# Spectral half reworked: packed mode-mixing matmuls, on-chip relayout by DMA, both image pairs processed together in the inverse transforms

A Trainium2 kernel in Tile, reviewed for correctness before it was run.

## The reference

~~~python
import numpy as np
import jax
import jax.numpy as jnp
def _softmax(x, axis=-1):
    return jax.nn.softmax(x, axis=axis)
def _gelu(x):
    return jax.nn.gelu(x, approximate=True)
def _silu(x):
    return jax.nn.silu(x)
def _sigmoid(x):
    return jax.nn.sigmoid(x)
def _layernorm(x, axis=-1, eps=1e-5):
    m = jnp.mean(x, axis=axis, keepdims=True)
    v = jnp.var(x, axis=axis, keepdims=True)
    return (x - m) / jnp.sqrt(v + eps)
def _scatter_add(tgt, idx, src, axis=0):
    return tgt.at[idx].add(src)
def _segment_sum(src, seg, n):
    return jax.ops.segment_sum(src, seg, n)
kernel_name = 'mk_conv_preact_d2_conv_nchw64_e1c7c7'
def setup_inputs(seed: int = 0):
    np.random.seed(seed)
    _w = jnp.asarray
    def _rec_inputs():
        import jax
        import jax.numpy as jnp
        _gk = jax.random.key(seed)
        x = -0.0006537 + 1.001 * jax.random.normal(jax.random.fold_in(_gk, 1), (4, 64, 96, 96), jnp.float32)
        return x
    x = _rec_inputs()
    def _L0_conv_setup():
        import jax, jax.numpy as jnp
        import numpy as np
        key = jax.random.key(seed)
        ks = jax.random.split(key, 10)
        B, C, H, W = (4, 64, 96, 96)
        C8 = C // 8
        R = C // 16
        s = 0.05
        return {'x': jax.random.normal(ks[0], (B, C, H, W), dtype=jnp.float32), 'wq': jax.random.normal(ks[1], (C8, C), dtype=jnp.float32) * s, 'bq': jnp.zeros((C8,), dtype=jnp.float32), 'wk': jax.random.normal(ks[2], (C8, C), dtype=jnp.float32) * s, 'bk': jnp.zeros((C8,), dtype=jnp.float32), 'wv': jax.random.normal(ks[3], (C, C), dtype=jnp.float32) * s, 'bv': jnp.zeros((C,), dtype=jnp.float32), 'ca_w1': jax.random.normal(ks[4], (R, C), dtype=jnp.float32) * s, 'ca_w2': jax.random.normal(ks[5], (C, R), dtype=jnp.float32) * s}
    _L0_conv_all = _L0_conv_setup()
    _L0_conv_in = {k: v for k, v in _L0_conv_all.items() if k in ('wq', 'bq', 'wk', 'bk', 'wv', 'bv', 'ca_w1', 'ca_w2', )}
    del _L0_conv_all
    def _L1_conv_setup():
        import jax, jax.numpy as jnp
        import numpy as np
        key = jax.random.key(seed)
        ks = jax.random.split(key, 5)
        B, C_in, C_out, H, W, k = (16, 64, 64, 256, 256, 16)
        scale = 1.0 / (C_in * C_out)
        return {'u': jax.random.normal(ks[0], (B, C_in, H, W), dtype=jnp.float32), 'W_pos_re': scale * jax.random.normal(ks[1], (C_in, C_out, k, k), dtype=jnp.float32), 'W_pos_im': scale * jax.random.normal(ks[2], (C_in, C_out, k, k), dtype=jnp.float32), 'W_neg_re': scale * jax.random.normal(ks[3], (C_in, C_out, k, k), dtype=jnp.float32), 'W_neg_im': scale * jax.random.normal(ks[4], (C_in, C_out, k, k), dtype=jnp.float32)}
    _L1_conv_all = _L1_conv_setup()
    _L1_conv_in = {k: v for k, v in _L1_conv_all.items() if k in ('W_pos_re', 'W_pos_im', 'W_neg_re', 'W_neg_im', )}
    del _L1_conv_all
    return {
        "x": x,
        "L0_conv_wq": _L0_conv_in["wq"],
        "L0_conv_bq": _L0_conv_in["bq"],
        "L0_conv_wk": _L0_conv_in["wk"],
        "L0_conv_bk": _L0_conv_in["bk"],
        "L0_conv_wv": _L0_conv_in["wv"],
        "L0_conv_bv": _L0_conv_in["bv"],
        "L0_conv_ca_w1": _L0_conv_in["ca_w1"],
        "L0_conv_ca_w2": _L0_conv_in["ca_w2"],
        "L1_conv_W_pos_re": _L1_conv_in["W_pos_re"],
        "L1_conv_W_pos_im": _L1_conv_in["W_pos_im"],
        "L1_conv_W_neg_re": _L1_conv_in["W_neg_re"],
        "L1_conv_W_neg_im": _L1_conv_in["W_neg_im"],
    }
def reference(x, L0_conv_wq, L0_conv_bq, L0_conv_wk, L0_conv_bk, L0_conv_wv, L0_conv_bv, L0_conv_ca_w1, L0_conv_ca_w2, L1_conv_W_pos_re, L1_conv_W_pos_im, L1_conv_W_neg_re, L1_conv_W_neg_im):
    import jax
    import jax.numpy as jnp
    def _L0_conv_ref(x, wq, bq, wk, bk, wv, bv, ca_w1, ca_w2):
        import jax, jax.numpy as jnp
        import numpy as np
        B, C, H, W = x.shape
        N = H * W
        q = jnp.einsum('bchw,oc->bohw', x, wq) + bq[None, :, None, None]
        k = jnp.einsum('bchw,oc->bohw', x, wk) + bk[None, :, None, None]
        v = jnp.einsum('bchw,oc->bohw', x, wv) + bv[None, :, None, None]
        Q = q.reshape(B, -1, N)
        K = k.reshape(B, -1, N)
        V = v.reshape(B, C, N)
        energy = jnp.einsum('bcn,bcm->bnm', Q, K)
        att = jax.nn.sigmoid(energy)
        out = jnp.einsum('bcm,bnm->bcn', V, att).reshape(B, C, H, W)
        out = out + x
        avg = out.mean(axis=(2, 3))
        mx = out.max(axis=(2, 3))
        def mlp(f):
            h = jax.nn.relu(jnp.einsum('bc,rc->br', f, ca_w1))
            return jnp.einsum('br,cr->bc', h, ca_w2)
        scale = jax.nn.sigmoid(mlp(avg) + mlp(mx))
        return out * scale[:, :, None, None]
    def _L1_conv_ref(u, W_pos_re, W_pos_im, W_neg_re, W_neg_im):
        import jax, jax.numpy as jnp
        import numpy as np
        B, C_in, H, W = u.shape
        C_out = W_pos_re.shape[1]
        k = W_pos_re.shape[2]
        W_half = W // 2 + 1
        k_h = min(k, H // 2)
        k_w = min(k, W_half)
        R_pos = (W_pos_re + 1j * W_pos_im)[:, :, :k_h, :k_w]
        R_neg = (W_neg_re + 1j * W_neg_im)[:, :, :k_h, :k_w]
        u_hat = jnp.fft.rfft2(u, norm='ortho')
        top = jnp.einsum('bchw,cohw->bohw', u_hat[:, :, :k_h, :k_w], R_pos)
        bot = jnp.einsum('bchw,cohw->bohw', u_hat[:, :, H - k_h:, :k_w], R_neg)
        v_hat = jnp.zeros((B, C_out, H, W_half), dtype=u_hat.dtype)
        v_hat = v_hat.at[:, :, :k_h, :k_w].set(top)
        v_hat = v_hat.at[:, :, H - k_h:, :k_w].set(bot)
        return jnp.fft.irfft2(v_hat, s=(H, W), norm='ortho')
    def _gn(v, G=32, eps=1e-5):
        B_, C_, H_, W_ = v.shape
        g = v.reshape(B_, G, C_ // G, H_, W_)
        m = jnp.mean(g, axis=(2, 3, 4), keepdims=True)
        s = jnp.var(g, axis=(2, 3, 4), keepdims=True)
        return ((g - m) / jnp.sqrt(s + eps)).reshape(v.shape)
    def _ln_c(v, eps=1e-6):
        m = jnp.mean(v, axis=1, keepdims=True)
        s = jnp.var(v, axis=1, keepdims=True)
        return (v - m) / jnp.sqrt(s + eps)
    def _ln_t(v, eps=1e-5):
        m = jnp.mean(v, axis=-1, keepdims=True)
        s = jnp.var(v, axis=-1, keepdims=True)
        return (v - m) / jnp.sqrt(s + eps)
    def _to_tokens(v):
        B_, C_, H_, W_ = v.shape
        return v.reshape(B_, C_, H_ * W_).transpose(0, 2, 1)
    def _from_tokens(t, like):
        B_, C_, H_, W_ = like.shape
        return t.transpose(0, 2, 1).reshape(B_, C_, H_, W_)
    x = x + _L0_conv_ref(_gn(x), L0_conv_wq, L0_conv_bq, L0_conv_wk, L0_conv_bk, L0_conv_wv, L0_conv_bv, L0_conv_ca_w1, L0_conv_ca_w2)
    x = x + _L1_conv_ref(_gn(x), L1_conv_W_pos_re, L1_conv_W_pos_im, L1_conv_W_neg_re, L1_conv_W_neg_im)
    return x
~~~

## The kernel before

This version passed the check below.

~~~python
from contextlib import ExitStack
import concourse.bass as bass
import concourse.tile as tile
from concourse import mybir
from concourse.masks import make_identity
from concourse._compat import with_exitstack
F32 = mybir.dt.float32
F32R = mybir.dt.float32r
AF = mybir.ActivationFunctionType
ALU = mybir.AluOpType
AX = mybir.AxisListType
PSUM = bass.MemoryType.PSUM
P = 128
B, C, H, W = 4, 64, 96, 96
N = H * W
NPAIR = B // 2
C8 = C // 8
R = C // 16
KW = 16
KH = 32
NB = 512
NBLK = N // NB
NCH = N // P
BURST = 6
PART = 3
WKH = 2
GN_EPS = 1e-5
@with_exitstack
def tile_kernel(ctx: ExitStack, tc: tile.TileContext, x, wqT, bq, wkT, bk, wvT, bv,
                w1T, w2T, spec, fw, fh, gh, gw, pairavg, low, out):
    nc = tc.nc
    xf = x.rearrange("b c h w -> (b c) (h w)")
    outf = out.rearrange("b c h w -> (b c) (h w)")
    const = ctx.enter_context(tc.tile_pool(name="const", bufs=1))
    xpool = ctx.enter_context(tc.tile_pool(name="xpool", bufs=1))
    small = ctx.enter_context(tc.tile_pool(name="small", bufs=2))
    xs = []
    for p in range(NPAIR):
        xt = xpool.tile([P, N], F32, tag=f"x{p}", name=f"x{p}")
        for s in range(4):
            cols = bass.ts(s, N // 4)
            nc.sync.dma_start(xt[:, cols], xf[bass.ts(p, P), cols])
        xs.append(xt)
    ident = const.tile([P, P], F32, tag="ident", name="ident")
    make_identity(nc, ident)
    pav = const.tile([P, P], F32, tag="pav", name="pav")
    nc.scalar.dma_start(pav, pairavg)
    nhalf = const.tile([P, 1], F32, tag="nhalf", name="nhalf")
    nc.vector.memset(nhalf, -0.5)
    def rep_weights(wT, bias, name):
        wt = const.tile([P, P], F32, tag=name, name=name)
        bt = const.tile([P, 1], F32, tag=name + "b", name=name + "b")
        nc.vector.memset(wt, 0.0)
        nc.vector.memset(bt, 0.0)
        for r in range(4):
            b = r % 2
            for g in range(4):
                o = 32 * r + 8 * g
                nc.scalar.dma_start(wt[b * C:(b + 1) * C, o:o + C8], wT)
                nc.scalar.dma_start(bt[o:o + C8, :], bias)
        return wt, bt
    wq_sb, bq_sb = rep_weights(wqT, bq, "wq")
    wk_sb, bk_sb = rep_weights(wkT, bk, "wk")
    low_sb = const.tile([P, 2], F32, tag="low", name="low_sb")
    nc.scalar.dma_start(low_sb, low)
    wv_sb = const.tile([P, P], F32, tag="wv", name="wv")
    w1_sb = const.tile([P, 2 * R], F32, tag="w1", name="w1")
    w2_sb = const.tile([2 * R, P], F32, tag="w2", name="w2")
    bv_sb = const.tile([P, 2, C], F32, tag="bv", name="bv")
    nc.vector.memset(wv_sb, 0.0)
    nc.vector.memset(w1_sb, 0.0)
    nc.vector.memset(w2_sb, 0.0)
    for b in range(2):
        nc.scalar.dma_start(wv_sb[b * C:(b + 1) * C, b * C:(b + 1) * C], wvT)
        nc.scalar.dma_start(w1_sb[b * C:(b + 1) * C, b * R:(b + 1) * R], w1T)
        nc.scalar.dma_start(w2_sb[b * R:(b + 1) * R, b * C:(b + 1) * C], w2T)
        nc.scalar.dma_start(bv_sb[:, b, :], bv.to_broadcast([P, C]))
    fw_sb = const.tile([W, 3 * KW], F32, tag="fw", name="fw_sb")
    fh_sb = const.tile([H, 2, 3 * KH], F32, tag="fh", name="fh_sb")
    gh_sb = const.tile([2 * KH, H], F32, tag="gh", name="gh_sb")
    gw_sb = const.tile([2 * KW, W], F32, tag="gw", name="gw_sb")
    nc.scalar.dma_start(fw_sb, fw)
    nc.scalar.dma_start(fh_sb, fh)
    nc.scalar.dma_start(gh_sb, gh)
    nc.scalar.dma_start(gw_sb, gw)
    turn = [0]
    def evacuate(dst, src):
        turn[0] ^= 1
        if turn[0]:
            nc.vector.tensor_copy(dst, src)
        else:
            nc.scalar.copy(dst, src)
    def bn(stats, xt, s):
        nc.vector.bn_stats(stats[:, s, :], xt[:, bass.ts(s, NB)])
    def group_stats(stats, pool, tag, name):
        mv = small.tile([P, 2], F32, tag="mv", name=f"mv_{name}")
        nc.vector.bn_aggr(mv, stats.rearrange("p s k -> p (s k)"))
        pm = pool.tile([P, NB], F32, tag=tag, name=f"pm_{name}")
        nc.tensor.matmul(pm[:, 0:1], pav, mv[:, 0:1], start=True, stop=True)
        mr = small.tile([P, 2], F32, tag="mr", name=f"mr_{name}")
        nc.vector.tensor_copy(mr[:, 0:1], pm[:, 0:1])
        d = small.tile([P, 1], F32, tag="d", name=f"d_{name}")
        nc.vector.tensor_tensor(d, mv[:, 0:1], mr[:, 0:1], ALU.subtract)
        t = small.tile([P, 1], F32, tag="t", name=f"t_{name}")
        nc.vector.scalar_tensor_tensor(t, d, d, mv[:, 1:2], ALU.mult, ALU.add)
        pv = pool.tile([P, NB], F32, tag=tag, name=f"pv_{name}")
        nc.tensor.matmul(pv[:, 0:1], pav, t, start=True, stop=True)
        ve = small.tile([P, 1], F32, tag="ve", name=f"ve_{name}")
        nc.vector.tensor_scalar(ve, pv[:, 0:1], GN_EPS, None, ALU.add)
        nc.gpsimd.tensor_tensor(mr[:, 1:2], ve, nhalf, ALU.pow)
        return mr
    def normalize(dst, src, mr):
        nc.vector.tensor_scalar(dst, src, mr[:, 0:1], mr[:, 1:2], ALU.subtract, ALU.mult)
    stats1 = []
    with tc.tile_pool(name="xn", bufs=1) as xnp, \
            tc.tile_pool(name="kv", bufs=1) as kvp, \
            tc.tile_pool(name="q", bufs=2) as qp, \
            tc.tile_pool(name="att", bufs=2) as attp, \
            tc.tile_pool(name="ps_s", bufs=1, space=PSUM) as ps_s, \
            tc.tile_pool(name="ps_a", bufs=2, space=PSUM) as ps_a:
        eb = [ps_s.tile([P, PART, NB], F32, tag=f"e{i}", name=f"e{i}") for i in range(2)]
        def halves(src, bias, name):
            u = qp.tile([P, NB], F32, tag="full", name=f"full_{name}")
            h = qp.tile([P, NB], F32R, tag="high", name=f"high_{name}")
            nc.vector.tensor_scalar(u, src, bias, None, ALU.add)
            nc.vector.tensor_copy(h, u)
            return u, h
        def low_or_high(dst, u, h, is_low):
            nc.vector.scalar_tensor_tensor(dst, h.bitcast(F32), is_low, u, ALU.mult, ALU.add)
        for p in range(NPAIR):
            xt = xs[p]
            stats = small.tile([P, NBLK, 6], F32, tag="stats", name=f"stats0_{p}")
            for s in range(NBLK):
                bn(stats, xt, s)
            mr = group_stats(stats, ps_a, "a", f"l0_{p}")
            xn = xnp.tile([P, N], F32, tag="xn", name=f"xn_{p}")
            kT = kvp.tile([P, NCH // 2, P], F32R, tag="kT", name=f"kT_{p}")
            vT = kvp.tile([P, NCH, P], F32, tag="vT", name=f"vT_{p}")
            for s in range(NBLK):
                cols = bass.ts(s, NB)
                normalize(xn[:, cols], xt[:, cols], mr)
                pp = eb[s % 2]
                nc.tensor.matmul(pp[:, 0, :], wk_sb, xn[:, cols], start=True, stop=True)
                for i in range(4):
                    j = 4 * s + i
                    nc.tensor.matmul(pp[:, 1, bass.ts(i, P)], xn[:, bass.ts(j, P)], wv_sb,
                                     start=True, stop=True)
                ku, kh = halves(pp[:, 0, :], bk_sb, f"k_{p}_{s}")
                for e in range(2):
                    rows = slice(64 * e, 64 * e + 64)
                    of_e = [t[rows, :].rearrange("p (a e m) -> p a e m", e=2, m=P)[:, :, e, :]
                            for t in (ku, kh)]
                    low_or_high(kT[rows, 2 * s:2 * s + 2, :], *of_e, low_sb[rows, 1:2])
                nc.vector.tensor_tensor(
                    vT[:, 4 * s:4 * s + 4, :],
                    pp[:, 1, :].rearrange("p (i m) -> p i m", m=P),
                    bv_sb.rearrange("p b c -> p (b c)").unsqueeze(1).to_broadcast([P, 4, P]),
                    ALU.add)
            sums = small.tile([P, NBLK], F32, tag="sums", name=f"sums_{p}")
            maxs = small.tile([P, NBLK], F32, tag="maxs", name=f"maxs_{p}")
            def project_q(n):
                pq = ps_a.tile([P, NB], F32, tag="a", name=f"pq_{p}_{n}")
                nc.tensor.matmul(pq, wq_sb, xn[:, bass.ts(n, NB)], start=True, stop=True)
                qu, qh = halves(pq, bq_sb, f"q_{p}_{n}")
                q = qp.tile([P, NB], F32R, tag="q", name=f"q_{p}_{n}")
                low_or_high(q, qu, qh, low_sb[:, 0:1])
                return q
            def energies(n, g, q):
                for i in range(BURST):
                    t = BURST * g + i
                    r = 32 * (t % 4)
                    nc.tensor.matmul(eb[i // PART][:, i % PART, :], kT[r:r + 32, t // 4, :],
                                     q[r:r + 32, :], start=True, stop=True)
                at = attp.tile([P, BURST, NB], F32, tag="att", name=f"at_{p}_{n}_{g}")
                for h in range(BURST // PART):
                    nc.scalar.activation(at[:, bass.ts(h, PART), :], eb[h], AF.Sigmoid)
                return at
            def values(acc, g, at):
                for i in range(BURST):
                    j, b = (BURST * g + i) // 2, i % 2
                    half = slice(b * C, (b + 1) * C)
                    nc.tensor.matmul(acc[half, :], vT[:, j, half], at[:, i, :],
                                     start=(j == 0), stop=(j == NCH - 1))
            bursts = 2 * NCH // BURST
            q = project_q(0)
            at = energies(0, 0, q)
            for n in range(NBLK):
                acc = ps_a.tile([P, NB], F32, tag="a", name=f"acc_{p}_{n}")
                for g in range(bursts):
                    nxt = None
                    if g + 1 < bursts:
                        nxt = energies(n, g + 1, q)
                    elif n + 1 < NBLK:
                        q = qn
                        nxt = energies(n + 1, 0, q)
                    values(acc, g, at)
                    at = nxt
                    if g == bursts - 4 and n + 1 < NBLK:
                        qn = project_q(n + 1)
                blk = xn[:, bass.ts(n, NB)]
                nc.vector.scalar_tensor_tensor(blk, acc, 1.0, blk, ALU.mult, ALU.add,
                                               accum_out=sums[:, n:n + 1])
                nc.vector.tensor_reduce(maxs[:, n:n + 1], blk, AX.X, ALU.max)
            f = small.tile([P, 2], F32, tag="f", name=f"f_{p}")
            tot = small.tile([P, 1], F32, tag="tot", name=f"tot_{p}")
            nc.vector.tensor_reduce(tot, sums, AX.X, ALU.add)
            nc.vector.tensor_scalar(f[:, 0:1], tot, 1.0 / N, None, ALU.mult)
            nc.vector.tensor_reduce(f[:, 1:2], maxs, AX.X, ALU.max)
            ph = ps_a.tile([P, NB], F32, tag="a", name=f"ph_{p}")
            nc.tensor.matmul(ph[:2 * R, 0:2], w1_sb, f, start=True, stop=True)
            hid = small.tile([2 * R, 2], F32, tag="hid", name=f"hid_{p}")
            nc.vector.tensor_scalar(hid, ph[:2 * R, 0:2], 0.0, None, ALU.max)
            pg = ps_a.tile([P, NB], F32, tag="a", name=f"pg_{p}")
            nc.tensor.matmul(pg[:, 0:2], w2_sb, hid, start=True, stop=True)
            gsum = small.tile([P, 1], F32, tag="gsum", name=f"gsum_{p}")
            nc.vector.tensor_reduce(gsum, pg[:, 0:2], AX.X, ALU.add)
            gate = small.tile([P, 1], F32, tag="gate", name=f"gate_{p}")
            nc.scalar.activation(gate, gsum, AF.Sigmoid)
            stats = const.tile([P, NBLK, 6], F32, tag=f"stats1_{p}", name=f"stats1_{p}")
            for s in range(NBLK):
                cols = bass.ts(s, NB)
                nc.vector.scalar_tensor_tensor(xt[:, cols], xn[:, cols], gate, xt[:, cols],
                                               ALU.mult, ALU.add)
                bn(stats, xt, s)
            stats1.append(stats)
    with tc.tile_pool(name="big", bufs=1) as big, \
            tc.tile_pool(name="wspec", bufs=3) as wp, \
            tc.tile_pool(name="strip", bufs=3) as sp, \
            tc.tile_pool(name="ps1", bufs=8, space=PSUM) as ps:
        def bank(name):
            return ps.tile([P, NB], F32, tag="b", name=name)
        u = big.tile([P, KH, KW, 3, B], F32, tag="u", name="u")
        for p in range(NPAIR):
            mr = group_stats(stats1[p], ps, "b", f"l1_{p}")
            xT = big.tile([W, H, P], F32, tag="t48", name=f"xT_{p}")
            for g in range(H // 4):
                strip = sp.tile([P, 4, W], F32, tag="strip", name=f"strip_{p}_{g}")
                normalize(strip.rearrange("p h w -> p (h w)"),
                          xs[p][:, bass.ts(g, 4 * W)], mr)
                pt = bank(f"pt_{p}_{g}")
                for i in range(4):
                    nc.tensor.transpose(pt[:W, bass.ts(i, P)], strip[:, i, :], ident)
                evacuate(xT[:, 4 * g:4 * g + 4, :],
                         pt[:W, :].rearrange("w (h m) -> w h m", m=P))
            a = big.tile([H, 2, KW, 3, C], F32, tag="t24", name=f"a_{p}")
            for g in range(P // 8):
                pa = bank(f"pa_{p}_{g}")
                for i in range(8):
                    nc.tensor.matmul(pa[:H, bass.ts(i, 3 * KW)], xT[:, :, 8 * g + i], fw_sb,
                                     start=True, stop=True)
                b, c0 = 8 * g // C, 8 * g % C
                evacuate(a[:, b, :, :, c0:c0 + 8].rearrange("h k s c -> h c s k"),
                         pa[:H, :8 * 3 * KW].rearrange("h (c s k) -> h c s k", s=3, k=KW))
            for b in range(2):
                for g in range(KW // 4):
                    pu = bank(f"pu_{p}_{b}_{g}")
                    for i in range(4):
                        kw = 4 * g + i
                        o = pu[:, bass.ts(i, 3 * KH)]
                        nc.tensor.matmul(
                            o, a[:, b, kw, 1:3, :].rearrange("h s c -> h (s c)"),
                            fh_sb[:, 0, :], start=True, stop=False)
                        nc.tensor.matmul(
                            o, a[:, b, kw, 0:2, :].rearrange("h s c -> h (s c)"),
                            fh_sb[:, 1, :], start=False, stop=True)
                    evacuate(
                        u[:, :, 4 * g:4 * g + 4, :, 2 * p + b].rearrange("q h k s -> q k s h"),
                        pu[:, :4 * 3 * KH].rearrange("q (k s h) -> q k s h", s=3, h=KH))
        v = big.tile([C, B, KW, 3, KH], F32, tag="t24", name="v")
        for g in range(KH // WKH):
            wt = wp.tile([P, WKH, KW, C], F32, tag="wt", name=f"wt_{g}")
            nc.sync.dma_start(wt.rearrange("q h k o -> q (h k o)"), spec[g])
            for i in range(WKH):
                kh = WKH * g + i
                pv = bank(f"pv_{kh}")
                for kw in range(KW):
                    nc.tensor.matmul(pv[:C, bass.ts(kw, 3 * B)], wt[:, i, kw, :],
                                     u[:, kh, kw, :, :].rearrange("q s b -> q (s b)"),
                                     start=True, stop=True)
                evacuate(v[:, :, :, :, kh].rearrange("o b k s -> o k s b"),
                         pv[:C, :KW * 3 * B].rearrange("o (k s b) -> o k s b", s=3, b=B))
        for p in range(NPAIR):
            vt = big.tile([2 * KH, 2, 2, KW, C], F32, tag="u", name=f"vt_{p}")
            for b in range(2):
                for e in range(2):
                    for g in range(KW // 8):
                        pt = bank(f"pvt_{p}_{b}_{e}_{g}")
                        for i in range(8):
                            nc.tensor.transpose(
                                pt[:2 * KH, bass.ts(i, C)],
                                v[:, 2 * p + b, 8 * g + i, 1 - e:3 - e, :]
                                .rearrange("o s h -> o (s h)"),
                                ident[:C, :C])
                        evacuate(vt[:, b, e, 8 * g:8 * g + 8, :],
                                 pt[:2 * KH, :].rearrange("q (k o) -> q k o", o=C))
            z = big.tile([2 * KW, H, P], F32, tag="t48", name=f"z_{p}")
            for g in range(P // 4):
                pz = bank(f"pz_{p}_{g}")
                for i in range(4):
                    b, o = (4 * g + i) // C, (4 * g + i) % C
                    nc.tensor.matmul(pz[:2 * KW, bass.ts(i, H)],
                                     vt[:, b, :, :, o].rearrange("q e k -> q (e k)"), gh_sb,
                                     start=True, stop=True)
                evacuate(z[:, :, 4 * g:4 * g + 4].rearrange("q h m -> q m h"),
                         pz[:2 * KW, :4 * H].rearrange("q (m h) -> q m h", h=H))
            for g in range(H // 4):
                py = bank(f"py_{p}_{g}")
                for i in range(4):
                    nc.tensor.matmul(py[:, bass.ts(i, W)], z[:, 4 * g + i, :], gw_sb,
                                     start=True, stop=True)
                cols = bass.ts(g, 4 * W)
                nc.vector.tensor_tensor(xs[p][:, cols], py[:, :4 * W], xs[p][:, cols], ALU.add)
                if g % 4 == 3:
                    cols = bass.ts(g // 4, 16 * W)
                    nc.sync.dma_start(outf[bass.ts(p, P), cols], xs[p][:, cols])
def _constants():
    import numpy as np
    kh = np.r_[0:KH // 2, H - KH // 2:H]
    kw = np.arange(KW)
    tw = 2 * np.pi * ((np.arange(W)[:, None] * kw) % W) / W
    th = 2 * np.pi * ((np.arange(H)[:, None] * kh) % H) / H
    cw, sw, ch, sh = np.cos(tw), np.sin(tw), np.cos(th), np.sin(th)
    ortho = 1.0 / np.sqrt(H * W)
    fw = np.concatenate([-sw, cw, sw], 1) * ortho
    fh = np.stack([np.concatenate([-sh, ch, sh], 1), np.concatenate([ch, sh, -ch], 1)], 1)
    gh = np.concatenate([ch.T, sh.T], 0)
    twice = np.where(kw == 0, 1.0, 2.0)[:, None] * ortho
    gw = np.concatenate([twice * cw.T, -twice * sw.T], 0)
    pairavg = np.kron(np.eye(P // 2), np.full((2, 2), 0.5))
    row = np.arange(P)
    low = -np.stack([row // 8 % 2, row // 16 % 2], 1)
    named = {"fw": fw, "fh": fh, "gh": gh, "gw": gw, "pairavg": pairavg, "low": low}
    return {k: np.ascontiguousarray(a, dtype=np.float32) for k, a in named.items()}
def kernel(**inputs):
    import numpy as np
    import concourse.bacc as bacc
    from concourse.bass_utils import run_bass_kernel_spmd
    given = {k: np.asarray(a) for k, a in inputs.items()}
    l0 = {k[len("L0_conv_"):]: a for k, a in given.items() if k.startswith("L0_conv_")}
    rows = [np.stack([given[f"L1_conv_W_{s}_re"], given[f"L1_conv_W_{s}_im"]])
            .transpose(3, 0, 1, 4, 2) for s in ("pos", "neg")]
    spec = np.concatenate(rows).reshape(KH // WKH, WKH, P, KW, C).transpose(0, 2, 1, 3, 4)
    sent = {
        "x": given["x"],
        "wqT": l0["wq"].T, "bq": l0["bq"].reshape(C8, 1),
        "wkT": l0["wk"].T, "bk": l0["bk"].reshape(C8, 1),
        "wvT": l0["wv"].T, "bv": l0["bv"].reshape(1, C),
        "w1T": l0["ca_w1"].T, "w2T": l0["ca_w2"].T,
        "spec": spec.reshape(KH // WKH, P, WKH * KW * C),
        **_constants(),
    }
    nc = bacc.Bacc("TRN2", target_bir_lowering=False, num_devices=1)
    arrays, args = {}, []
    for name, a in sent.items():
        arrays[f"in_{name}_dram"] = np.ascontiguousarray(a)
        args.append(nc.dram_tensor(f"in_{name}_dram", a.shape, mybir.dt.from_np(a.dtype),
                                   kind="ExternalInput").ap())
    args.append(nc.dram_tensor("out_0_dram", (B, C, H, W), F32, kind="ExternalOutput").ap())
    with tile.TileContext(nc) as tc:
        tile_kernel(tc, *args)
    r = run_bass_kernel_spmd(nc, [arrays], core_ids=[0])
    return r.results[0]["out_0_dram"]
~~~

## The change

The change speeds up the Fourier layer by filling the PE array. The mode-mixing step makes the spectrum the stationary operand, padded to 32 columns, so four `kh` rows occupy four 32-partition column groups of one bank. Small DMAs then scatter the result into `vt`, replacing the PE transposes. Both inverse transforms run on replicated `gh_sb` and `gw_sb`, so the two pairs and the two image halves work in different parts of the array, and deeper weight buffering keeps the loads ahead.

~~~diff
--- before.py
+++ after.py
@@ -22,9 +22,9 @@
 NBLK = N // NB
 NCH = N // P
 BURST = 6
 PART = 3
-WKH = 2
+UPAD = 32 - 3 * B
 GN_EPS = 1e-5
 @with_exitstack
 def tile_kernel(ctx: ExitStack, tc: tile.TileContext, x, wqT, bq, wkT, bk, wvT, bv,
                 w1T, w2T, spec, fw, fh, gh, gw, pairavg, low, out):
@@ -76,14 +76,16 @@
         nc.scalar.dma_start(w2_sb[b * R:(b + 1) * R, b * C:(b + 1) * C], w2T)
         nc.scalar.dma_start(bv_sb[:, b, :], bv.to_broadcast([P, C]))
     fw_sb = const.tile([W, 3 * KW], F32, tag="fw", name="fw_sb")
     fh_sb = const.tile([H, 2, 3 * KH], F32, tag="fh", name="fh_sb")
-    gh_sb = const.tile([2 * KH, H], F32, tag="gh", name="gh_sb")
-    gw_sb = const.tile([2 * KW, W], F32, tag="gw", name="gw_sb")
+    gh_sb = const.tile([P, H], F32, tag="gh", name="gh_sb")
+    gw_sb = const.tile([P, W], F32, tag="gw", name="gw_sb")
     nc.scalar.dma_start(fw_sb, fw)
     nc.scalar.dma_start(fh_sb, fh)
-    nc.scalar.dma_start(gh_sb, gh)
-    nc.scalar.dma_start(gw_sb, gw)
+    for r in range(2):
+        nc.scalar.dma_start(gh_sb[bass.ts(r, 2 * KH), :], gh)
+    for r in range(4):
+        nc.scalar.dma_start(gw_sb[bass.ts(r, 2 * KW), :], gw)
     turn = [0]
     def evacuate(dst, src):
         turn[0] ^= 1
         if turn[0]:
@@ -223,14 +225,17 @@
                                                ALU.mult, ALU.add)
                 bn(stats, xt, s)
             stats1.append(stats)
     with tc.tile_pool(name="big", bufs=1) as big, \
-            tc.tile_pool(name="wspec", bufs=3) as wp, \
+            tc.tile_pool(name="wspec", bufs=8) as wp, \
             tc.tile_pool(name="strip", bufs=3) as sp, \
+            tc.tile_pool(name="vm", bufs=3) as vmp, \
             tc.tile_pool(name="ps1", bufs=8, space=PSUM) as ps:
         def bank(name):
             return ps.tile([P, NB], F32, tag="b", name=name)
-        u = big.tile([P, KH, KW, 3, B], F32, tag="u", name="u")
+        ut = big.tile([P, KH * KW * 3 * B + UPAD], F32, tag="u", name="u")
+        nc.vector.memset(ut[:, KH * KW * 3 * B:], 0.0)
+        u = ut[:, :KH * KW * 3 * B].rearrange("q (h k s b) -> q h k s b", k=KW, s=3, b=B)
         for p in range(NPAIR):
             mr = group_stats(stats1[p], ps, "b", f"l1_{p}")
             xT = big.tile([W, H, P], F32, tag="t48", name=f"xT_{p}")
             for g in range(H // 4):
@@ -265,55 +270,71 @@
                             fh_sb[:, 1, :], start=False, stop=True)
                     evacuate(
                         u[:, :, 4 * g:4 * g + 4, :, 2 * p + b].rearrange("q h k s -> q k s h"),
                         pu[:, :4 * 3 * KH].rearrange("q (k s h) -> q k s h", s=3, h=KH))
-        v = big.tile([C, B, KW, 3, KH], F32, tag="t24", name="v")
-        for g in range(KH // WKH):
-            wt = wp.tile([P, WKH, KW, C], F32, tag="wt", name=f"wt_{g}")
-            nc.sync.dma_start(wt.rearrange("q h k o -> q (h k o)"), spec[g])
-            for i in range(WKH):
-                kh = WKH * g + i
-                pv = bank(f"pv_{kh}")
-                for kw in range(KW):
-                    nc.tensor.matmul(pv[:C, bass.ts(kw, 3 * B)], wt[:, i, kw, :],
-                                     u[:, kh, kw, :, :].rearrange("q s b -> q (s b)"),
-                                     start=True, stop=True)
-                evacuate(v[:, :, :, :, kh].rearrange("o b k s -> o k s b"),
-                         pv[:C, :KW * 3 * B].rearrange("o (k s b) -> o k s b", s=3, b=B))
-        for p in range(NPAIR):
-            vt = big.tile([2 * KH, 2, 2, KW, C], F32, tag="u", name=f"vt_{p}")
-            for b in range(2):
-                for e in range(2):
-                    for g in range(KW // 8):
-                        pt = bank(f"pvt_{p}_{b}_{e}_{g}")
-                        for i in range(8):
-                            nc.tensor.transpose(
-                                pt[:2 * KH, bass.ts(i, C)],
-                                v[:, 2 * p + b, 8 * g + i, 1 - e:3 - e, :]
-                                .rearrange("o s h -> o (s h)"),
-                                ident[:C, :C])
-                        evacuate(vt[:, b, e, 8 * g:8 * g + 8, :],
-                                 pt[:2 * KH, :].rearrange("q (k o) -> q k o", o=C))
-            z = big.tile([2 * KW, H, P], F32, tag="t48", name=f"z_{p}")
-            for g in range(P // 4):
-                pz = bank(f"pz_{p}_{g}")
-                for i in range(4):
-                    b, o = (4 * g + i) // C, (4 * g + i) % C
-                    nc.tensor.matmul(pz[:2 * KW, bass.ts(i, H)],
-                                     vt[:, b, :, :, o].rearrange("q e k -> q (e k)"), gh_sb,
-                                     start=True, stop=True)
-                evacuate(z[:, :, 4 * g:4 * g + 4].rearrange("q h m -> q m h"),
-                         pz[:2 * KW, :4 * H].rearrange("q (m h) -> q m h", h=H))
-            for g in range(H // 4):
-                py = bank(f"py_{p}_{g}")
-                for i in range(4):
-                    nc.tensor.matmul(py[:, bass.ts(i, W)], z[:, 4 * g + i, :], gw_sb,
-                                     start=True, stop=True)
-                cols = bass.ts(g, 4 * W)
-                nc.vector.tensor_tensor(xs[p][:, cols], py[:, :4 * W], xs[p][:, cols], ALU.add)
-                if g % 4 == 3:
-                    cols = bass.ts(g // 4, 16 * W)
-                    nc.sync.dma_start(outf[bass.ts(p, P), cols], xs[p][:, cols])
+        vt = big.tile([P, 2, 2, KW, C], F32, tag="t24", name="vt")
+        queues = [nc.sync, nc.scalar, nc.gpsimd]
+        for q in range(KH // 4):
+            wts = []
+            for g in range(4):
+                wt = wp.tile([P, KW, C], F32, tag="wt", name=f"wt_{q}_{g}")
+                nc.sync.dma_start(wt.rearrange("q k o -> q (k o)"), spec[4 * q + g])
+                wts.append(wt)
+            vm = vmp.tile([P, KW, C], F32, tag="vm", name=f"vm_{q}")
+            for half in range(2):
+                pv = bank(f"pv_{q}_{half}")
+                for k in range(KW // 2):
+                    kw = half * (KW // 2) + k
+                    for g in range(4):
+                        at = ((4 * q + g) * KW + kw) * 3 * B
+                        nc.tensor.matmul(pv[bass.ts(g, 32), bass.ts(k, C)], ut[:, at:at + 32],
+                                         wts[g][:, kw, :], start=True, stop=True)
+                evacuate(vm[:, bass.ts(half, KW // 2), :],
+                         pv.rearrange("q (k o) -> q k o", o=C))
+            rows = vm.rearrange("(g r) k o -> g r (k o)", g=4)
+            for e in range(2):
+                for part in range(2):
+                    slot = ((1, 2), (0, 1))[e][part]
+                    for p in range(NPAIR):
+                        for b in range(2):
+                            to = 64 * p + 32 * part + 4 * q
+                            queues[(2 * e + part) % 2].dma_start(
+                                vt[to:to + 4, b, e, :, :].rearrange("q k o -> q (k o)"),
+                                rows[:, B * slot + 2 * p + b, :])
+        HH = H // 2
+        z = big.tile([P, HH, P], F32, tag="t48", name="z")
+        for m0 in range(0, P, 10):
+            n = min(10, P - m0)
+            pz = [bank(f"pz_{m0}_{p}") for p in range(NPAIR)]
+            for i in range(n):
+                b, o = divmod(m0 + i, C)
+                for half in range(2):
+                    for p in range(NPAIR):
+                        rows = bass.ts(p, 2 * KH)
+                        nc.tensor.matmul(
+                            pz[p][bass.ts(2 * p + half, 2 * KW), bass.ts(i, HH)],
+                            vt[rows, b, :, :, o].rearrange("q e k -> q (e k)"),
+                            gh_sb[rows, bass.ts(half, HH)], start=True, stop=True)
+            for p in range(NPAIR):
+                rows = bass.ts(p, 4 * KW)
+                evacuate(z[rows, :, m0:m0 + n].rearrange("q h m -> q m h"),
+                         pz[p][rows, :n * HH].rearrange("q (m h) -> q m h", h=HH))
+        HG = 4
+        for g in range(H // 2 // HG):
+            py = [bank(f"py_{g}_{r}") for r in range(4)]
+            for i in range(HG):
+                for r in range(4):
+                    rows = bass.ts(r, 2 * KW)
+                    nc.tensor.matmul(py[r][:, bass.ts(i, W)], z[rows, HG * g + i, :],
+                                     gw_sb[rows, :], start=True, stop=True)
+            for r in range(4):
+                p, first = r // 2, r % 2 * (H // 2)
+                cols = bass.ds((first + HG * g) * W, HG * W)
+                nc.vector.tensor_tensor(xs[p][:, cols], py[r][:, :HG * W], xs[p][:, cols],
+                                        ALU.add)
+                if g % 3 == 2:
+                    cols = bass.ds((first + HG * (g - 2)) * W, 3 * HG * W)
+                    queues[r % 2].dma_start(outf[bass.ts(p, P), cols], xs[p][:, cols])
 def _constants():
     import numpy as np
     kh = np.r_[0:KH // 2, H - KH // 2:H]
     kw = np.arange(KW)
@@ -338,16 +359,16 @@
     given = {k: np.asarray(a) for k, a in inputs.items()}
     l0 = {k[len("L0_conv_"):]: a for k, a in given.items() if k.startswith("L0_conv_")}
     rows = [np.stack([given[f"L1_conv_W_{s}_re"], given[f"L1_conv_W_{s}_im"]])
             .transpose(3, 0, 1, 4, 2) for s in ("pos", "neg")]
-    spec = np.concatenate(rows).reshape(KH // WKH, WKH, P, KW, C).transpose(0, 2, 1, 3, 4)
+    spec = np.concatenate(rows)
     sent = {
         "x": given["x"],
         "wqT": l0["wq"].T, "bq": l0["bq"].reshape(C8, 1),
         "wkT": l0["wk"].T, "bk": l0["bk"].reshape(C8, 1),
         "wvT": l0["wv"].T, "bv": l0["bv"].reshape(1, C),
         "w1T": l0["ca_w1"].T, "w2T": l0["ca_w2"].T,
-        "spec": spec.reshape(KH // WKH, P, WKH * KW * C),
+        "spec": spec.reshape(KH, P, KW * C),
         **_constants(),
     }
     nc = bacc.Bacc("TRN2", target_bir_lowering=False, num_devices=1)
     arrays, args = {}, []
~~~

## The check

The check is the build for the chip, then a run in the instruction-level simulator with its race detector on. The run must end, and the outputs must be finite and agree with the reference within bounds. The ways it can end:

A. it passes
B. a data race: two accesses to the same memory (SBUF, PSUM or DRAM) that nothing orders, a PSUM bank conflict among them
C. a semaphore race: a wait that different increments can meet, or an increment or clear that is not ordered with a wait and can change what the wait sees
D. deadlock or hang: instructions wait on each other for ever, whether the build finds the cycle, the simulator stops, or the run times out
E. NaN or inf turns up in an output or on the way
F. wrong values: finite, but they differ from the reference by more than the check allows
G. a read of memory that was never written or still holds another tile's data, or an access out of bounds
H. the build refuses the kernel: no space, an operand or instruction that the hardware rules do not allow, or a check of the builder such as low-precision accumulation
I. the chip stops the program with an error

## The review, before the run

**SBUF space (least trusted).** All figures are bytes per partition, with each tag charged its largest tile times `bufs` and rounded up to 32.

Held for the whole kernel:
- `xpool` holds two tiles of 9216 fp32, which is 73728.
- `const` holds seven 512-byte tiles, five 32-byte ones, `fw` 192, `fh` 768, `gh` and `gw` 384 each, and two `stats1` at 448. That is 6368.
- `small` holds 960 over its tags, times two, which is 1920.
- The sum is 82016.

Second phase before the change:
- `big` was 24576 + 49152 + 24576 = 98304.
- `wspec` was 3 × 8192 = 24576, and `strip` was 3 × 1536 = 4608.
- With the held part this comes to 209504.

The attention phase needs 129024 + 82016 = 211040. The Trainium skill's page "SBUF — State Buffer" gives 224 KiB active and about 208 KiB (212992) usable after the DMA-descriptor scratch. Both phases fitted with 2 to 4 KB to spare.

Second phase after the change:
- `ut` is 6164 fp32, or 24656, rounded to 24672.
- Tag `t48` is still sized by `xT`, 96 × 128 × 4 = 49152. The smaller `z` (24576) saves nothing.
- Tag `t24` is still sized by `a`, 24576. The smaller `vt` (16384) saves nothing.
- `tc.tile_pool(name="wspec", bufs=8)` with `wp.tile([P, KW, C], ...)` is 8 × 4096 = 32768.
- `strip` is 4608.
- The new `tc.tile_pool(name="vm", bufs=3)` is 12288.
- These sum to 148064, and with the held part to 230080.

That is about 17 KB above 212992, and above even the full 229376 bytes of active SRAM. All five pools of the phase are open in one `with`, and `xpool`, `const` and `small` stay open around them. The attention pools have closed by then, so they cannot be blamed or reclaimed. Nothing in the change offsets the roughly 20 KB added.

**Stationary overread.** The last `at` is (31·16 + 15)·12 = 6132, and 6132 + 32 = 6164, exactly the width of `ut`. The 20 tail columns are set by `nc.vector.memset(ut[:, KH * KW * 3 * B:], 0.0)`. Elsewhere the 20 extra columns are neighbouring written modes, with 8 of the tail columns for the `at` before the last, and their output rows 12–31 are never copied to `vt`. Safe.

**PSUM.**
- `pv` is 8 × 64 = 512 columns in four quadrants, fully written before `evacuate`.
- Each product is a single `start=True, stop=True` matmul, so no open accumulation is disturbed.
- `pz` uses 10 × 48 = 480 columns. The last group has 8 maps and reads only 384.
- The different row tiles of the `pz` and `py` steps go to different banks.
- At most four `py` or two `pz` banks form one group, against eight slots.

**Layout.**
- A `pv` row is 32g + 4s + b. `rows[:, B * slot + 2 * p + b, :]` takes four partitions stepping by 32 through dim 0, which a DMA may do.
- The destination `64 * p + 32 * part + 4 * q` + g matches the cosine-then-sine rows of `gh`.
- Slots (1,2) and (0,1) equal the old `1 - e:3 - e`.
- The `z` quadrant 2p + half agrees with `p, first = r // 2, r % 2 * (H // 2)`.
- The host `spec[4 * q + g]` has shape [P, KW·C], matching `wt`.

**Ordering and slots.** Semaphores are generated from tile accesses. Four `wt` tiles live at once against eight slots. `vt` waits for the last read of `a`, and `z` for the last read of `xT`; neither wait is circular. The 16 DMAs per trip write disjoint parts of `vt`, which all 128 rows fill before use. Output stores follow the adds on the same columns and cover three groups of 384 columns each.

**Numerics.** Everything stays fp32 with the same sums as before, so no new error is expected.

The one serious suspicion left open is capacity, and the arithmetic closes it against the kernel.

A 0.07, B 0.01, C 0.005, D 0.01, E 0.005, F 0.02, G 0.01, H 0.865, I 0.005

Forecast: H

## The result

The version was refused by the build.

~~~text
ValueError: Not enough space for pool "wspec" with 32 kb per partition, max_allocated=0 in MemoryType.SB. There was 31.65625 kb per partition left
  Pool allocated at kernel.py:229
  line 381, in kernel: tile_kernel(tc, *args)
~~~

## The repair

A later version passed the same check. Against the failing version:

~~~diff
--- before.py
+++ after.py
@@ -226,9 +226,9 @@
                 bn(stats, xt, s)
             stats1.append(stats)
     with tc.tile_pool(name="big", bufs=1) as big, \
-            tc.tile_pool(name="wspec", bufs=8) as wp, \
-            tc.tile_pool(name="strip", bufs=3) as sp, \
-            tc.tile_pool(name="vm", bufs=3) as vmp, \
+            tc.tile_pool(name="wspec", bufs=5) as wp, \
+            tc.tile_pool(name="strip", bufs=2) as sp, \
+            tc.tile_pool(name="vm", bufs=2) as vmp, \
             tc.tile_pool(name="ps1", bufs=8, space=PSUM) as ps:
         def bank(name):
             return ps.tile([P, NB], F32, tag="b", name=name)
~~~

## Why

The SBUF pools open together in the second phase ask for more bytes per partition than are left. The lines are these three:

`tc.tile_pool(name="wspec", bufs=8) as wp, \`
`tc.tile_pool(name="strip", bufs=3) as sp, \`
`tc.tile_pool(name="vm", bufs=3) as vmp, \`

They share one `with` with `big`, while `const`, `xpool` and `small` stay open around it.

**What is already held.** Counting each tag at its largest tile times `bufs`, rounded up to 32 bytes, `xpool` is 73728, `const` 6368 and `small` 1920. That is 82016 bytes.

**What `big` takes.** Tag `u` is (6144 + 20) × 4 = 24656, rounded to 24672. Tag `t48` is 49152, set by `xT`. Tag `t24` is 24576, set by `a`. The sum is 98400. The new `z` is half the old one, and `vt` is smaller than the `v` whose place it takes under `t24`, but `xT` and `a` still size the tags.

**The refusal.** A `wt` of `[P, KW, C]` fp32 is 16 × 64 × 4 = 4096 bytes. Eight of them are 32768, the tool's "32 kb per partition". The "31.65625 kb per partition left" is 32416 bytes, so `wspec` is short by 352. The tool names kernel.py:229, which is the `wspec` line.

`strip` (3 × 1536 = 4608) and `vm` (3 × 4096 = 12288) come after it. The full shortfall is 352 + 4608 + 12288 = 17248 bytes, so with `wspec` cut to 7 and nothing else changed, a later pool would have been refused (not run).

**Why the version before fitted.** Its `wspec` was 3 × 8192 = 24576, and it had no `vm`. With `big` at 98304 and `strip` at 4608, the phase took 127488. The change added 8192 for `wspec`, 12288 for `vm` and 96 for the padding of `u`.

**The repair.** It sets `wspec` to 5 (20480), `strip` to 2 (3072) and `vm` to 2 (8192). The sum is 31744, which fits in 32416 with 672 spare. With `wspec` at 5, both other cuts are needed: `strip` at 3 gives 33280, and `vm` at 3 gives 35840.

This is a cure: the demand now fits. Five slots still cover the four `wt` tiles that `wts` keeps live in a trip, with one to prefetch into. Nothing else changed, so the padded stationary reads, the DMA relayout and the paired inverse transforms passed as written. Their logic has no part in the fault, though the relayout's `vm` pool and the 96 bytes of padding count in the demand.

**Not settled.**
- With these counts the builder's budget comes to 82016 + 98400 + 32416 = 212832 bytes, 160 below 208 KiB. What accounts for the 160 is not shown.
- The meaning of "max_allocated=0" is not shown.
- The time cost of the smaller buffer counts is not shown.

## On a chip

No program was produced, so nothing reached a chip. The limit is still a physical one: the Trainium skill's page "SBUF — State Buffer" gives 224 KiB of active SRAM per partition on trn2, about 208 KiB of it usable, with no memory behind the addresses above the active part. The counted demand of 230080 bytes exceeds even the full 229376, so these pools, with each tile rounded up to 32 bytes, could not all be placed without overlap.

## The review in hindsight

The review was right in both letter and cause. The deciding step was to add up every pool open at once, including those held from the start, and then to size each tag by its largest tile: "Tag `t48` is still sized by `xT`", "Tag `t24` is still sized by `a`". That removed the apparent saving from the smaller `z` and `vt` and left the new `wspec` and `vm` bytes uncovered.

Its excess of "about 17 KB" agrees with the tool. The shortfall at `wspec` plus the two later pools is 17248 bytes; against its own budget of 212992 it had 17088.

Two small gaps remain. It took 208 KiB as the exact budget, where the tool's figure implies 160 bytes less. It also did not say which pool would be refused first, though its own figures give it: 212992 − 82016 − 98400 = 32576, already below the 32768 of `wspec`.

## What to carry to other kernels

When a change adds a pool or raises `bufs`, add up bytes per partition for all pools open at that moment, including those opened at the top of the kernel. Charge each tag its largest tile times `bufs`: shrinking one tile saves nothing while a larger one shares its tag. A refusal names one pool and what was left there, so count the pools opened after it as well before choosing new buffer counts, and keep enough slots for the tiles that live together.
